# A change to a kernel

A Trainium2 kernel in raw Bass. Each change is traced through the code before it is run; then its result is given, and at the end why.

## The inputs

The reference program's inputs, by name, type and shape:

~~~text
L0_attn_x: float32 [2, 1024, 128]
L0_attn_Wq_down: float32 [128, 1024]
L0_attn_Wk_down: float32 [128, 1024]
L0_attn_Wv_down: float32 [128, 1024]
L0_attn_Wq_up_c: float32 [64, 4]
L0_attn_Wq_up_e: float32 [64, 4]
L0_attn_Wk_up_c: float32 [64, 4]
L0_attn_Wk_up_e: float32 [64, 4]
L0_attn_Wv_up: float32 [64, 8]
L0_attn_Wc: float32 [128, 128]
L0_ffn_gate_w: float32 [8, 128]
L0_ffn_expert_bias: float32 [8]
L0_ffn_w_up: float32 [8, 176, 128]
L0_ffn_w_down: float32 [8, 128, 176]
L0_ffn_shared_w_up: float32 [176, 128]
L0_ffn_shared_w_down: float32 [128, 176]
L1_attn_Wq: float32 [128, 128]
L1_attn_bq: float32 [128]
L1_attn_Wk: float32 [128, 128]
L1_attn_bk: float32 [128]
L1_attn_Wv: float32 [128, 128]
L1_attn_bv: float32 [128]
L1_attn_Wo: float32 [128, 128]
L1_attn_bo: float32 [128]
L1_ffn_w_router: float32 [128]
L1_ffn_W_qkv: float32 [384, 128]
L1_ffn_W_out: float32 [128, 128]
L1_ffn_g1: float32 [128]
L1_ffn_g2: float32 [128]
L1_ffn_W1: float32 [341, 128]
L1_ffn_W2: float32 [341, 128]
L1_ffn_W3: float32 [128, 341]
~~~

## The kernel

This version passes the check below. Parts that the changes do not touch are left out, as marked.

~~~python
from contextlib import ExitStack
import numpy as np
from concourse import mybir
F32 = mybir.dt.float32
BF16 = mybir.dt.bfloat16
ACT = mybir.ActivationFunctionType
ALU = mybir.AluOpType
AX = mybir.AxisListType
P = 128
B, T, C = 2, 1024, 128
H, DH, LAT = 16, 8, 64
TILES = B * T // P
CHUNKS = 4
TC = TILES // CHUNKS
CW = TC * P
G = 4
NG = B * H // G
KT = T // P
E, HID, HH = 8, 176, 88
TOP = 64
DFF, FC = 341, 3
SCALE = 1.0 / float(np.sqrt(DH))
LN_EPS, RMS_EPS = 1e-5, 1e-6
NEG = -1e30
Q_PARTS = (0, 0, 1, 1, 0, 2)
K_PARTS = (0, 1, 0, 1, 2, 0)
NPROD = len(Q_PARTS)
STACK = DH * NPROD
STACK_M = STACK + 3
VW = DH + 1
JOBS = KT * G
class Plan:
    def __init__(self, causal):
        self.causal = causal
        self.steps = [(qh, kt) for qh in range(2) for kt in range(4 * qh + 4 if causal else KT)]
        self.n = len(self.steps)
        self.jobs = [(qt, j) for qt in range(KT) for j in range(G)]
        job_cost = [self.keys(qt) // P for qt, _ in self.jobs]
        step_cost = [4 - self.skipped(qh, kt) // P for qh, kt in self.steps]
        self.beside, at, done = [], 0, 0.0
        for i in range(self.n):
            done += step_cost[i] * sum(job_cost) / sum(step_cost)
            upto = at
            while upto < JOBS and (sum(job_cost[:upto + 1]) <= done + 1e-6 or i == self.n - 1):
                upto += 1
            self.beside.append(list(range(at, upto)))
            at = upto
        self.half = next(i for i, (qh, _) in enumerate(self.steps) if qh == 1)
        first_max = next(i for i, b in enumerate(self.beside) if JOBS // 2 - 1 in b)
        self.small = {1: "max1", 2: "out1", self.half + 1: "out0",
                      max(self.half + 2, first_max + 2): "max0"}
        assert len(self.small) == 4 and max(self.small) < self.n
    def keys(self, qt):
        return (qt + 1) * P if self.causal else T
    def skipped(self, qh, kt):
        return max(0, kt * P - qh * 512) if self.causal else 0
    def diagonal(self, qh, kt):
        return self.causal and kt * P >= qh * 512
PLANS = (Plan(True), Plan(False))
NORMS = {("ln0", 1): 0, ("post0", 0): 1, ("post0", 1): 2, ("post1", 0): 3, ("post1", 1): 4,
         ("post2", 0): 5, ("post2", 1): 6, ("post3", 0): 7}
ADDS = {"post0": 0, "post1": 1, "post2": 2, "post3": 3}
TURNED = {"ln0": 0, "post0": 1, "post1": 2}
def norms_before(name, half, c):
    return CHUNKS * NORMS[name, half] + c
def adds_before(name, c):
    return CHUNKS * ADDS[name] + c
def turned_before(name, c):
    return CHUNKS * TURNED[name] + c
UNITS = E + 1
UP_BANK = (1, 3)
def unit(u):
    return u // E * UNITS + u % E + 1
def expert(v):
    if not 0 <= v < CHUNKS * UNITS or v % UNITS == 0:
        return None
    return v // UNITS * E + v % UNITS - 1
TURN = {"max1": 0, "out1": 1, "out0": 2, "max0": 3}
def turn(kind, n, first=False):
    if first:
        return {"max1": 1, "out0": 2, "max0": 3}[kind]
    return 4 * n + TURN[kind]
def periods(eng, emit, last=NG - 1):
    emit(0, 0, 0, True, False)
    with eng.Fori(0, (NG - 2) // 2) as i:
        emit(2 * i + 1, 1, i, False, False)
        emit(2 * i + 2, 0, i + 1, False, False)
    emit(NG - 1, 1, NG // 2 - 1, False, True)
def build(nc, a, out):
    ctx = ExitStack()
    with ctx:
        sems = {}
        def sb(name, shape, dt=F32):
            return ctx.enter_context(nc.sbuf_tensor(name, shape, dt))
        def sem(name):
            if name not in sems:
                sems[name] = ctx.enter_context(nc.semaphore(name))
            return sems[name]
        def dram(name, shape, dt):
            return nc.dram_tensor(name, shape, dt, kind="Internal").ap()
        X = sb("X", [P, TILES, C])
        XN = sb("XN", [P, TILES, C])
        XNT = sb("XNT", [P, TILES * P])
        TMP = sb("TMP", [P, TILES, C])
        Y = sb("Y", [P, KT, NG, G * DH])
        YB = Y[:, :, :, :].rearrange("p k n d -> p (k n d)").rearrange("p (t c) -> p t c", t=TILES)
        YT = sb("YT", [P, TILES * P])
        bn = sb("bn", [P, TILES, 6])
        mv = sb("mv", [P, TILES, 2])
        veps = sb("veps", [P, TILES])
        rstd = sb("rstd", [P, TILES])
        neg_half = sb("neg_half", [P, TILES])
        ident = sb("ident", [P, P])
        masks = sb("masks", [P, 2, P])
        ident_bf = sb("ident_bf", [P, P], BF16)
        mask_bf = sb("mask_bf", [P, 2, P], BF16)
        ones_row = sb("ones_row", [1, P])
        rope = TMP[:, :, :].rearrange("p t c -> p (t c)").rearrange("p (a t) -> p a t", a=2)
        arena = sb("arena", [P, 6144])
        down = arena[0:LAT, :].rearrange("p (s h c) -> p s h c", s=3, h=H)
# ... lines 121 to 130 left out
        SQ, TQ = (sb(n, [P, 2, G, T], BF16) for n in ("SQ", "TQ"))
        SK, TK = (sb(n, [P, 2, G // 2, T], BF16) for n in ("SK", "TK"))
        VS = sb("VS", [P, 2, KT, G, VW])
# ... lines 134 to 140 left out
        OS = sb("OS", [P, 2, 512])
# ... lines 142 to 153 left out
        erank = sb("erank", [P, TILES, E])
        esel = sb("esel", [P, TILES, E])
        pick = sb("pick", [3 * E, E])
        pick_bf = sb("pick_bf", [3 * E, E], BF16)
        arena_bf = arena[:, :].bitcast(BF16)
        xsT = arena_bf[:, 0:2 * CW].rearrange("p (u q) -> p u q", u=2)
        eout = arena_bf[:, 2 * CW:4 * CW].rearrange("p (u q) -> p u q", u=2)
        hrelu = arena_bf[0:HH, 4 * CW:8 * CW].rearrange("p (u k q) -> p u k q", u=2, k=2)
        hsq = arena_bf[0:HH, 8 * CW:12 * CW].rearrange("p (u k q) -> p u k q", u=2, k=2)
# ... lines 163 to 168 left out
        ps = ctx.enter_context(nc.psum_tensor("ps", [P, 8, 512], F32))
        def bank(i, n=1):
            return ps[:, i:i + n, :].rearrange("p a b -> p (a b)")
        split_d = [dram(f"split{i}", [2, B, 3, P, T], BF16) for i in range(2)]
        stack_d = [dram(f"stack{i}", [2, NG, 2, P, T], BF16) for i in range(2)]
        nmax_d = [dram(f"nmaxd{i}", [2, 2, 48, P], BF16) for i in range(2)]
        score_d = dram("score_d", [TILES, P], F32)
        FF = ffn_buffers(sb, full, rest, XNT, TMP, YT, arena)
# ... lines 177 to 197 left out
            def restack(L, w):
                b, side = w // 2, w % 2
                sp.wait_ge(sem(f"split_done{L}"), w + 1)
                sp.dma_start(split_d[L][side, b].rearrange("k p t -> p k t"), parts[:, w, :, :])\
                    .then_inc(sem(f"split_out{L}{w}"), 16)
            def products(L, w):
                b, side = w // 2, w % 2
                sp.wait_ge(sem(f"split_out{L}{w}"), 16)
                rows = stack_d[L][side, NG // 2 * b:NG // 2 * (b + 1)]\
                    .rearrange("g r (e s) t -> (g r e) s t", e=2)
                for i, k in enumerate((Q_PARTS, K_PARTS)[side]):
                    sp.dma_start(rows[:, DH * i:DH * (i + 1), :],
                                 split_d[L][side, b, k].rearrange("(h d) t -> h d t", d=DH))\
                        .then_inc(sem(f"stacked{L}{b}"), 16)
            def load_first(L, n, par):
                for side, dst in ((0, SQ), (1, SK)):
                    for e in range(2):
                        heads = slice(e, G, 2) if side == 0 else slice(0, G // 2)
                        sp.dma_start(dst[64 * e:64 * e + STACK, par, heads, :],
                                     stack_d[L][side, n, :, 64 * e:64 * e + STACK, :]
                                     .rearrange("r s t -> s r t")).then_inc(sem(f"first_in{L}{par}"), 16)
            def load_second(L, n, par):
                for side, dst in ((0, TQ), (1, TK)):
                    for e in range(2):
                        heads = slice(e, G, 2) if side == 0 else slice(0, G // 2)
                        sp.dma_start(dst[64 * e:64 * e + STACK, par, heads, :],
                                     stack_d[L][side, n, :, 64 * e:64 * e + STACK, :]
                                     .rearrange("r s t -> s r t")).then_inc(sem(f"second_in{L}{par}"), 16)
                sp.dma_start(VS[:, par].rearrange("p k j v -> p (k j v)"),
                             Vx[:, n].rearrange("p k j v -> p (k j v)")).then_inc(sem(f"second_in{L}{par}"), 16)
            def place_max(L, turns, n, par, qh):
                sp.wait_ge(sem(f"small_done{L}"), turns + 1)
                sp.dma_start(nmax_d[L][par, qh], nmaxT[:, par, qh, :]).then_inc(sem(f"max_out{L}{qh}"), 16)
                sp.wait_ge(sem(f"max_out{L}{qh}"), 16 * (n + 1))
                for e in range(2):
                    sp.dma_start(TQ[64 * e + STACK:64 * e + STACK_M, par, e:G:2, 512 * qh:512 * qh + 512],
                                 nmax_d[L][par, qh, 24 * e:24 * e + 24, :]
                                 .rearrange("(i r q) t -> i r (q t)", i=3, r=2))\
                        .then_inc(sem(f"max_in{L}{qh}"), 16)
# ... lines 237 to 254 left out
                def period(n, par, first=False, more_first=True, more_second=True, last=False):
                    if more_first:
                        sp.wait_ge(sem(f"rowmax{L}"), JOBS * (n + 1))
                        load_first(L, n + 2, par)
                    if not first and more_second:
                        sp.wait_ge(sem(f"pv{L}"), plan.n * n)
                        load_second(L, n + 1, 1 - par)
                    place_max(L, turn("max1", n, first), n, par, 1)
                    if not last:
                        place_max(L, turn("max0", n, first), n + 1, 1 - par, 0)
# ... lines 265 to 282 left out
        def _(pool):
# ... lines 284 to 292 left out
            def inv_std(name, c, half):
                done, k = sem("norm_rstd"), norms_before(name, half, c)
                t = slice(TC * c, TC * c + TC)
                pool.wait_ge(sem("norm_stats"), k + 1)
                pool.tensor_scalar(veps[:, t], mv[:, t, 1], LN_EPS, None, ALU.add).then_inc(done, 1)
                pool.wait_ge(done, 2 * k + 1)
                pool.tensor_tensor(rstd[:, t], veps[:, t], neg_half[:, t], ALU.pow).then_inc(done, 1)
            def residual(name, c):
                pool.wait_ge(sem("normed"), TC * (norms_before(name, 0, c) + 1))
                t = slice(TC * c, TC * c + TC)
                pool.tensor_tensor(X[:, t, :], X[:, t, :], TMP[:, t, :], ALU.add)\
                    .then_inc(sem("x_added"), 1)
            def post(name, more):
                for c in range(CHUNKS):
                    inv_std(name, c, 0)
                for c in range(CHUNKS):
                    residual(name, c)
                if more:
                    for c in range(CHUNKS):
                        inv_std(name, c, 1)
            no_score = zeros[:, 0:E].unsqueeze(1).to_broadcast([P, TILES, E])
            def split(L):
                for w in range(4):
                    pool.wait_ge(sem(f"part0_{L}"), w + 1)
                    pool.tensor_tensor(rest[:, w % 2, :], full[:, w % 2, :], parts[:, w, 0, :],
                                       ALU.subtract).then_inc(sem(f"rest_{L}"), 1)
# ... lines 319 to 353 left out
            for c in range(CHUNKS):
                pool.wait_ge(sem("hrelu"), UNITS * c + 1)
                if c:
                    pool.wait_ge(sem("shared_ps"), c)
                pool.tensor_tensor(hs2, hs, hs, ALU.mult).then_inc(sem("shared_sq"), 1)
            post("post1", True)
            split(1)
            split_max(1)
            post("post2", True)
            for i in range(2):
                pool.wait_ge(sem(f"ssq{i}"), 1)
                pool.tensor_scalar(FF["small"][:, 2 * i:2 * i + 1], FF["ssq"][:, i:i + 1], 1.0 / C, RMS_EPS,
                                   ALU.mult, ALU.add).then_inc(sem(f"rms{i}"), 1)
                pool.wait_ge(sem(f"rms{i}"), 1)
                pool.tensor_tensor(FF["small"][:, 2 * i + 1:2 * i + 2], FF["small"][:, 2 * i:2 * i + 1],
# ... lines 369 to 371 left out
        def _(act):
            act.wait_ge(sem("const_in"), 32)
            act.activation(ident_bf[:, :], ident[:, :], ACT.Copy).then_inc(sem("act_const"), 1)
            act.activation(mask_bf[:, :, :], masks[:, :, :], ACT.Copy).then_inc(sem("act_const"), 1)
            def to_xnT(name):
                for c in range(CHUNKS):
                    act.wait_ge(sem("xnT_ps"), turned_before(name, c) + 1)
                    act.activation(XNT[:, CW * c:CW * c + CW], bank(c), ACT.Copy)\
                        .then_inc(sem("xnT"), 1)
            def project(L):
                def q_or_k(w):
                    act.wait_ge(sem(f"qk_ps{L}"), w + 1)
                    if w >= 2:
                        act.wait_ge(sem(f"split_done{L}"), w - 1)
                    act.activation(full[:, w % 2, :], bank(QK_BANK[w], 2), ACT.Identity,
                                   bias=bqk[:, w % 2:w % 2 + 1]).then_inc(sem(f"qk_full{L}"), 1)
                def part(w, k):
                    act.wait_ge(sem(f"qk_full{L}" if k == 0 else f"rest_{L}"), w + 1)
                    act.activation(parts[:, w, k, :], (full, rest)[k][:, w % 2, :], ACT.Copy)\
                        .then_inc(sem(f"part{k}_{L}"), 1)
                def values(b):
                    act.wait_ge(sem(f"v_ps{L}"), b + 1)
                    v = bank(V_BANK[b], 2).rearrange("p (k g j d) -> p k g j d", k=KT, g=G, j=G)
                    for g in range(G):
                        act.activation(Vx[:, G * b + g, :, :, 0:DH], v[:, :, g], ACT.Copy)\
                            .then_inc(sem(f"v_done{L}"), 1)
                for b in range(B):
# ... lines 399 to 405 left out
            def attend(L, plan):
                exps, pv, ev = sem(f"exp{L}"), sem(f"pv{L}"), sem(f"out_copied{L}")
                def copy_out(qh, turns, n_pv):
                    act.wait_ge(pv, n_pv)
                    act.activation(OS[:, qh, :], bank(6), ACT.Copy).then_inc(ev, 1)
                def period(n, par, rounds, first, last):
                    for s, (qh, kt) in enumerate(plan.steps):
                        c0 = plan.skipped(qh, kt)
                        for j in range(G):
                            act.wait_ge(sem(f"second_ps{L}"), (plan.n * n + s) * G + j + 1)
                            if j == 0 and not (first and s < 2):
                                act.wait_ge(pv, plan.n * n + s - 1)
                            act.activation(probs[:, s % 2, j, c0:512], ps[:, 4 + j % 2, c0:512],
                                           ACT.Exp, scale=SCALE).then_inc(exps, 1)
                        if s == 0 and not first:
                            copy_out(1, None, plan.n * n)
                        if s == plan.half:
                            copy_out(0, None, plan.n * n + plan.half)
                periods(act, period)
                copy_out(1, None, plan.n * NG)
            def copy_yT(L):
                for c in range(CHUNKS):
                    act.wait_ge(sem(f"yT_ps{L}"), c + 1)
                    act.activation(YT[:, CW * c:CW * c + CW], bank(c), ACT.Copy).then_inc(sem(f"yT{L}"), 1)
            to_xnT("ln0")
            project(0)
            act.wait_ge(sem("later_in"), 16 * LATER)
            act.activation(moe_b[:, 0:E * HID], moe_f[:, 0:E * HID], ACT.Copy).then_inc(sem("moe_bf"), 1)
            act.activation(moe_b[0:HH, E * HID:], moe_f[0:HH, E * HID:], ACT.Copy).then_inc(sem("moe_bf"), 1)
            act.wait_ge(sem("moe_bf"), 2)
            act.activation(pick_bf[:, :], pick[:, :], ACT.Copy).then_inc(sem("moe_bf"), 1)
            attend(0, PLANS[0])
            copy_yT(0)
            to_xnT("post0")
            act.wait_ge(sem("gate_ps"), 1)
            act.activation(esc[:, :, :].rearrange("p t e -> p (t e)"), bank(7)[:, 0:TILES * E], ACT.Exp, scale=-1.0)\
                .then_inc(sem("gate_exp"), 1)
            for i in range(B):
                act.wait_ge(sem("esc3T_ps"), i + 1)
                act.activation(esc3T[:, T * i:T * i + T], bank(5 + i).bitcast(BF16)[0:3 * E, :], ACT.Copy)\
                    .then_inc(sem("esc3T"), 1)
            def relu(v):
                c, s = divmod(v, UNITS)
                act.wait_ge(sem("up_ps"), v + 1)
                if s == 0:
                    if c:
                        act.wait_ge(sem("shared_sq"), c)
                    dst = hs
                else:
                    u = expert(v)
                    if u >= 2:
                        act.wait_ge(sem("hsq"), u - 1)
                    dst = hrelu[:, u % 2]
                act.activation(dst, ps[0:HH, UP_BANK[v % 2]:UP_BANK[v % 2] + 2, :], ACT.Relu)\
                    .then_inc(sem("hrelu"), 1)
            def masked_out(u):
                c, e = divmod(u, E)
                act.wait_ge(sem("down_ps"), u + 1)
                if u >= 2:
                    act.wait_ge(sem("eacc"), u - 1)
                for t in range(TC):
                    i = TC * c + t
                    act.activation(eout[:, u % 2, P * t:P * t + P], ps[:, 5 + u % 2, P * t:P * t + P], ACT.Copy,
                                   scale=esel[:, i, e:e + 1]).then_inc(sem("eout"), 1)
            act.wait_ge(sem("esel"), 1)
            for i in range(CHUNKS * UNITS + 6):
                if i < CHUNKS * UNITS:
                    relu(i)
                u = expert(i - 3)
                if u is not None:
                    masked_out(u)
                u = expert(i - 5)
                if u is not None and u % E == E - 1:
                    c = u // E
                    act.wait_ge(sem("eacc"), u + 1)
                    act.activation(YB[:, TC * c:TC * c + TC, :], bank(7).rearrange("p (t c) -> p t c", t=TC),
                                   ACT.Copy).then_inc(sem("moe_out"), 1)
            to_xnT("post1")
            project(1)
            attend(1, PLANS[1])
            copy_yT(1)
            act_ffn(act, sem, bank, ps, FF)
        @block.vector
        def _(dve):
            def moments(name, half, c, src):
                st, k = sem("norm_bn"), norms_before(name, half, c)
                for t in range(TC):
                    dve.bn_stats(bn[:, TC * c + t, :], src(c, t)).then_inc(st, 1)
                for t in range(TC):
                    dve.wait_ge(st, TC * k + t + 1)
                    ins = dve.bn_aggr(mv[:, TC * c + t, :], bn[:, TC * c + t, :])
                ins.then_inc(sem("norm_stats"), 1)
            def norm(name, half, c, src, dst):
                dve.wait_ge(sem("norm_rstd"), 2 * norms_before(name, half, c) + 2)
                for t in range(TC):
                    i = TC * c + t
                    dve.tensor_scalar(dst[:, i, :], src(c, t), mv[:, i, 0:1], rstd[:, i:i + 1],
                                      ALU.subtract, ALU.mult).then_inc(sem("normed"), 1)
            def x_tile(c, t):
                return X[:, TC * c + t, :]
            def ps_tile(c, t):
                return ps[:, 4 + c, P * t:P * t + P]
            def yb_tile(c, t):
                return YB[:, TC * c + t, :]
            def post(name, ready, src, more):
                for c in range(CHUNKS):
                    dve.wait_ge(sem(ready), c + 1)
                    moments(name, 0, c, src)
                for c in range(CHUNKS):
                    norm(name, 0, c, src, TMP)
                if more:
                    for c in range(CHUNKS):
                        dve.wait_ge(sem("x_added"), adds_before(name, c) + 1)
                        moments(name, 1, c, x_tile)
                    for c in range(CHUNKS):
                        norm(name, 1, c, x_tile, XN)
            def last_part(L, w):
                dve.wait_ge(sem(f"part1_{L}"), w + 1)
                dve.tensor_tensor(parts[:, w, 2, :], rest[:, w % 2, :], parts[:, w, 1, :], ALU.subtract)\
                    .then_inc(sem(f"split_done{L}"), 1)
            def rotate(w):
                step = sem("rotated")
                dve.wait_ge(sem("qk_ps0"), w + 1)
                if w >= 2:
                    dve.wait_ge(sem("split_done0"), w - 1)
                dve.tensor_tensor(full[:, w % 2, :], bank(QK_BANK[w], 2), rope[:, 0, :], ALU.mult)\
                    .then_inc(step, 1)
                dve.tensor_tensor(rest[:, w % 2, :], bank(QK_BANK[w] + 2, 2), rope[:, 1, :], ALU.mult)\
                    .then_inc(step, 1)
                dve.wait_ge(step, 2 * w + 2)
                dve.tensor_tensor(full[:, w % 2, :], full[:, w % 2, :], rest[:, w % 2, :], ALU.add)\
                    .then_inc(sem("qk_full0"), 1)
            def attend(L, plan):
                maxed, small = sem(f"rowmax{L}"), sem(f"small_done{L}")
                def row_max(n, par, jj):
                    qt, j = plan.jobs[jj]
                    pair, e = divmod(j, 2)
                    dve.wait_ge(sem(f"first_ps{L}"), JOBS * n + jj + 1)
                    dve.tensor_reduce(nmax[:, par, qt // 4, e, 4 * pair + qt % 4:4 * pair + qt % 4 + 1],
                                      bank(2 * e, 2)[:, 0:plan.keys(qt)], AX.X, ALU.max, negate=True)\
                        .then_inc(maxed, 1)
                def copy_max(turns, par, qh):
                    dve.wait_ge(sem(f"small_ps{L}"), turns + 1)
                    dve.tensor_copy(nmaxT[:, par, qh, :], bank(7).bitcast(BF16)[0:48, 0:P]).then_inc(small, 1)
                def normalise(turns, n, qh):
                    dve.wait_ge(sem(f"small_ps{L}"), turns + 1)
                    o = bank(7).rearrange("p (x v) -> p x v", v=32)
                    dve.reciprocal(rden[:, qh, :], o[:, :, DH]).then_inc(sem(f"rden{L}"), 1)
                    dve.wait_ge(sem(f"rden{L}"), 2 * n + qh + 1)
                    dve.tensor_tensor(Y[:, 4 * qh:4 * qh + 4, n, :].rearrange("p k (j d) -> p k j d", j=G),
                                      o[:, :, 0:DH].rearrange("p (k j) d -> p k j d", j=G),
                                      rden[:, qh, :].rearrange("p (k j) -> p k j", j=G).unsqueeze(3)
                                      .to_broadcast([P, 4, G, DH]), ALU.mult)\
                        .then_inc(small, 1)
                for jj in range(JOBS):
                    row_max(0, 0, jj)
                copy_max(0, 0, 0)
                def period(n, par, rounds, first, last):
                    for s in range(plan.n):
                        if not last:
                            for jj in plan.beside[s]:
                                row_max(n + 1, 1 - par, jj)
                        kind = plan.small.get(s)
                        if kind == "max1":
                            copy_max(turn(kind, n, first), par, 1)
                        if kind == "max0" and not last:
                            copy_max(turn(kind, n, first), 1 - par, 0)
                        if kind == "out0":
                            normalise(turn(kind, n, first), n, 0)
                        if kind == "out1" and not first:
                            normalise(turn(kind, n, first), n - 1, 1)
                periods(dve, period)
                normalise(turn("max0", NG - 1), NG - 1, 1)
            dve.wait_ge(sem("w0_in"), 64)
            for q in (0, 2):
                plain = ups[:, q, 4:8].rearrange("p (i k) -> p i k", k=2)
                turned = ups[:, q + 1, 4:8].rearrange("p (i k) -> p i k", k=2)
                dve.memset(ups[:, q + 1, 0:4], 0.0).then_inc(sem("ups_rot"), 1)
                dve.tensor_scalar(turned[:, :, 0], plain[:, :, 1], -1.0, None, ALU.mult).then_inc(sem("ups_rot"), 1)
                dve.tensor_copy(turned[:, :, 1], plain[:, :, 0]).then_inc(sem("ups_rot"), 1)
            dve.wait_ge(sem("folded_ps"), 1)
# ... lines 587 to 603 left out
            rotate(3)
            last_part(0, 2)
            last_part(0, 3)
            attend(0, PLANS[0])
            post("post0", "branch_ps0", ps_tile, True)
            step = sem("route")
            sc, bi = esc[:, :, :], ebi[:, :, :]
            mine = bi.unsqueeze(3).to_broadcast([P, TILES, E, E])
            theirs = bi.unsqueeze(2).to_broadcast([P, TILES, E, E])
            x0, x1 = cmp[:, 0], cmp[:, 1]
            bias = ebias[:, :].unsqueeze(1).to_broadcast([P, TILES, E])
            before = before8[:, :, :].unsqueeze(1).to_broadcast([P, TILES, E, E])
            dve.wait_ge(sem("gate_exp"), 1)
            dve.tensor_scalar(sc, sc, 1.0, None, ALU.add).then_inc(step, 1)
            dve.wait_ge(step, 1)
            dve.reciprocal(sc, sc).then_inc(step, 1)
            dve.wait_ge(step, 2)
            dve.tensor_tensor(bi, sc, bias, ALU.add).then_inc(step, 1)
            dve.wait_ge(step, 3)
            dve.tensor_tensor(x1, theirs, mine, ALU.is_equal).then_inc(step, 1)
            dve.tensor_tensor(x0, theirs, mine, ALU.is_gt).then_inc(step, 1)
            dve.wait_ge(step, 4)
            dve.tensor_tensor(x1, x1, before, ALU.mult).then_inc(step, 1)
            dve.wait_ge(step, 6)
            dve.tensor_tensor(x0, x0, x1, ALU.add).then_inc(step, 1)
            dve.wait_ge(step, 7)
            dve.tensor_reduce(erank[:, :, :], x0, AX.X, ALU.add).then_inc(step, 1)
            dve.wait_ge(step, 8)
            dve.tensor_scalar(esel[:, :, :], erank[:, :, :], 1.5, None, ALU.is_lt).then_inc(sem("esel"), 1)
            def scale_in(u):
                c, e = divmod(u, E)
                dve.wait_ge(sem("score_ps"), u + 1)
                if u >= 2:
                    dve.wait_ge(sem("up_ps"), unit(u - 2) + 1)
                dve.tensor_tensor(xsT[:, u % 2, :], XNT[:, CW * c:CW * c + CW], bank(0), ALU.mult)\
                    .then_inc(sem("xsT"), 1)
            def square(u):
                dve.wait_ge(sem("hrelu"), unit(u) + 1)
                if u >= 2:
                    dve.wait_ge(sem("down_ps"), u - 1)
                dve.tensor_tensor(hsq[:, u % 2], hrelu[:, u % 2], hrelu[:, u % 2], ALU.mult)\
                    .then_inc(sem("hsq"), 1)
            for i in range(-2, CHUNKS * UNITS + 2):
                if expert(i + 2) is not None:
                    scale_in(expert(i + 2))
                if expert(i - 1) is not None:
                    square(expert(i - 1))
            post("post1", "moe_out", yb_tile, True)
            last_order = (0, 1, 2, 3)
            for w in last_order:
                last_part(1, w)
            attend(1, PLANS[1])
            post("post2", "branch_ps1", ps_tile, True)
            dve_ffn(dve, sem, bank, ps, FF, XN, YB)
            post("post3", "ffn_out", yb_tile, False)
        @block.tensor
        def _(pe):
            def transpose_xn(name):
                for c in range(CHUNKS):
                    pe.wait_ge(sem("normed"), TC * (norms_before(name, 1, c) + 1))
                    for t in range(TC):
                        ins = pe.transpose(ps[:, c, P * t:P * t + P], XN[:, TC * c + t, :], ident[:, :])
                    ins.then_inc(sem("xnT_ps"), 1)
            def project(L, xn):
                def q_or_k(w):
                    b, side = divmod(w, 2)
                    pe.wait_ge(sem("xnT"), turned_before(xn, 2 * b + 2))
                    if w == 2:
                        pe.wait_ge(sem(f"qk_full{L}"), 2)
                    if w == 3:
                        pe.wait_ge(sem(f"v_done{L}"), 4)
                    for r in range(2 - L):
                        for c in range(2):
                            ins = pe.matmul(ps[:, QK_BANK[w] + 2 * r + c, :], wqk[L][:, side, r, :],
                                            XNT[:, T * b + CW * c:T * b + CW * c + CW], start=True, stop=True)
                    ins.then_inc(sem(f"qk_ps{L}"), 1)
                def values(b):
                    pe.wait_ge(sem(f"qk_full{L}"), 2 * b + 1)
                    for k in range(KT):
                        o = bank(V_BANK[b], 2)[:, P * k:P * k + P]
                        ins = pe.matmul(o, XNT[:, T * b + P * k:T * b + P * k + P], wv[L][:, :],
                                        start=True, stop=not L)
                        if L:
                            ins = pe.matmul(o, ones_row[:, :], bvo[:, 0, :], start=False, stop=True)
                    ins.then_inc(sem(f"v_ps{L}"), 1)
                for b in range(B):
                    if b == 0:
                        pe.wait_ge(sem("xnT"), turned_before(xn, CHUNKS))
                    q_or_k(2 * b)
                    q_or_k(2 * b + 1)
                    values(b)
            def attend(L, plan):
                first, second, pv, small = (sem(f"{k}{L}") for k in ("first_ps", "second_ps", "pv", "small_ps"))
                exps, maxed, small_done = sem(f"exp{L}"), sem(f"rowmax{L}"), sem(f"small_done{L}")
                def first_job(n, par, rounds, jj, prologue=False):
                    qt, j = plan.jobs[jj]
                    pair, e = divmod(j, 2)
                    if jj == 0:
                        pe.wait_ge(sem(f"first_in{L}{par}"), 64 * (rounds + 1))
                    if not (prologue and jj < 2):
                        pe.wait_ge(maxed, JOBS * n + jj - 1)
                    keys = plan.keys(qt)
                    for k0 in range(0, keys, 512):
                        k1 = min(keys, k0 + 512)
                        masked = plan.causal and k1 == keys
                        ins = pe.matmul(ps[:, 2 * e + k0 // 512, 0:k1 - k0],
                                        SQ[:, par, j, P * qt:P * qt + P], SK[:, par, pair, k0:k1],
                                        start=True, stop=not masked)
                        if masked:
                            ins = pe.matmul(ps[:, 2 * e + k0 // 512, k1 - k0 - P:k1 - k0],
                                            ident_bf[:, :], mask_bf[:, 0, :], start=False, stop=True)
                    ins.then_inc(first, 1)
                def scores(n, par, rounds, s, j, begin):
                    qh, kt = plan.steps[s]
                    pair, e = divmod(j, 2)
                    c0 = plan.skipped(qh, kt)
                    if s == 0 and j == 0:
                        pe.wait_ge(sem(f"second_in{L}{par}"), 80 * (rounds + 1))
                    if kt == 0 and j == 0:
                        pe.wait_ge(sem(f"max_in{L}{qh}"), 32 * (n + 1))
                    if not (begin and s == 0 and j < 2):
                        pe.wait_ge(exps, (plan.n * n + s) * G + j - 1)
                    diagonal = plan.diagonal(qh, kt)
                    ins = pe.matmul(ps[:, 4 + e, c0:512], TK[:, par, pair, P * kt:P * kt + P],
                                    TQ[:, par, j, 512 * qh + c0:512 * qh + 512],
                                    start=True, stop=not diagonal)
                    if diagonal:
                        ins = pe.matmul(ps[:, 4 + e, c0:c0 + P], ident_bf[:, :], mask_bf[:, 1, :],
                                        start=False, stop=True)
                    ins.then_inc(second, 1)
                def times_values(n, par, s, begin):
                    qh, kt = plan.steps[s]
                    c0 = plan.skipped(qh, kt)
                    pe.wait_ge(exps, (plan.n * n + s + 1) * G)
                    if kt == 0 and not (begin and qh == 0):
                        pe.wait_ge(sem(f"out_copied{L}"), 2 * n + qh)
                    end = s == plan.n - 1 or plan.steps[s + 1][0] != qh
                    for j in range(G):
                        ins = pe.matmul(ps[32 * j:32 * j + VW, 6, c0:512], VS[:, par, kt, j, :],
                                        probs[:, s % 2, j, c0:512], start=(kt == 0), stop=end)
                    ins.then_inc(pv, 1)
                def max_rows(turns, n, par, qh, begin=False):
                    if not begin:
                        pe.wait_ge(small_done, turns)
                    pe.wait_ge(sem(f"max3_{L}"), 8 * n + 4 * qh + 4)
                    pe.transpose(bank(7).bitcast(BF16)[:, 0:P], nmax3_cols[:, par, qh, :], ident_bf[:, :])\
                        .then_inc(small, 1)
                def out_rows(turns, n, qh):
                    pe.wait_ge(small_done, turns)
                    pe.wait_ge(sem(f"out_copied{L}"), 2 * n + qh + 1)
                    for q in range(4):
                        ins = pe.transpose(ps[:, 7, P * q:P * q + P], OS[:, qh, P * q:P * q + P], ident[:, :])
                    ins.then_inc(small, 1)
# ... lines 757 to 759 left out
                def period(n, par, rounds, begin, last):
                    for s in range(plan.n):
                        beside = [] if last else plan.beside[s]
                        for j in range(G):
                            scores(n, par, rounds, s, j, begin)
                            for jj in beside[len(beside) * j // G:len(beside) * (j + 1) // G]:
                                first_job(n + 1, 1 - par, rounds + par, jj)
                        if s:
                            times_values(n, par, s - 1, begin)
                        elif not begin:
                            times_values(n - 1, 1 - par, plan.n - 1, False)
                        kind = plan.small.get(s)
                        if kind == "max1":
                            max_rows(turn(kind, n, begin), n, par, 1)
                        if kind == "max0" and not last:
                            max_rows(turn(kind, n, begin), n + 1, 1 - par, 0)
                        if kind == "out0":
                            out_rows(turn(kind, n, begin), n, 0)
                        if kind == "out1" and not begin:
                            out_rows(turn(kind, n, begin), n - 1, 1)
                periods(pe, period)
                times_values(NG - 1, 1, plan.n - 1, False)
                out_rows(turn("max0", NG - 1), NG - 1, 1)
            def project_out(L):
                pe.wait_ge(sem(f"small_done{L}"), 4 * NG)
                for c in range(CHUNKS):
                    for t in range(TC):
                        b, k = divmod(TC * c + t, KT)
                        ins = pe.transpose(ps[:, c, P * t:P * t + P],
                                           Y[:, k, G * b:G * b + G, :].rearrange("p g d -> p (g d)"), ident[:, :])
                    ins.then_inc(sem(f"yT_ps{L}"), 1)
                for c in range(CHUNKS):
                    pe.wait_ge(sem(f"yT{L}"), c + 1)
                    for t in range(TC):
                        o = ps[:, 4 + c, P * t:P * t + P]
                        ins = pe.matmul(o, YT[:, CW * c + P * t:CW * c + P * t + P], wo[L][:, :],
                                        start=True, stop=not L)
                        if L:
                            ins = pe.matmul(o, ones_row[:, :], bvo[:, 1, :], start=False, stop=True)
# ... lines 799 to 810 left out
            pe.wait_ge(sem("folded"), 3)
            transpose_xn("ln0")
            project(0, "ln0")
            pe.wait_ge(sem("act_const"), 2)
            pe.wait_ge(sem("qk_full0"), 4)
            pe.wait_ge(sem("v_done0"), 8)
            attend(0, PLANS[0])
            pe.wait_ge(sem("later_in"), 16 * LATER)
            project_out(0)
            transpose_xn("post0")
            pe.wait_ge(sem("xnT"), turned_before("post0", CHUNKS))
            for i in range(TILES):
                ins = pe.matmul(ps[:, 7, E * i:E * i + E], XNT[:, P * i:P * i + P], gateT[:, :],
                                start=True, stop=True)
            ins.then_inc(sem("gate_ps"), 1)
            pe.wait_ge(sem("score3"), 5)
            for i in range(B):
                for t in range(KT):
                    ins = pe.transpose(bank(5 + i).bitcast(BF16)[0:3 * E, P * t:P * t + P],
                                       esc3[:, KT * i + t].rearrange("p e i -> p (e i)"), ident_bf[:, :])
                ins.then_inc(sem("esc3T_ps"), 1)
            pe.wait_ge(sem("moe_bf"), 3)
            pe.wait_ge(sem("esc3T"), B)
            def spread_score(u):
                c, e = divmod(u, E)
                if u:
                    pe.wait_ge(sem("xsT"), u)
                pe.matmul(ps[:, 0, :], pick_bf[:, e:e + 1].to_broadcast([3 * E, P]), esc3T[:, CW * c:CW * c + CW],
                          start=True, stop=True).then_inc(sem("score_ps"), 1)
            def up(v):
                c, s = divmod(v, UNITS)
                if s:
                    pe.wait_ge(sem("xsT"), expert(v) + 1)
                if v >= 2:
                    pe.wait_ge(sem("hrelu"), v - 1)
                for k in range(2):
                    if s == 0:
                        w, x = supT[:, HH * k:HH * k + HH], XNT[:, CW * c:CW * c + CW]
                    else:
                        w, x = wup_bf[:, s - 1, HH * k:HH * k + HH], xsT[:, expert(v) % 2, :]
                    ins = pe.matmul(ps[0:HH, UP_BANK[v % 2] + k, :], w, x, start=True, stop=True)
                ins.then_inc(sem("up_ps"), 1)
            def expert_down(u):
                c, e = divmod(u, E)
                pe.wait_ge(sem("hsq"), u + 1)
                if u >= 2:
                    pe.wait_ge(sem("eout"), TC * (u - 1))
                for t in range(TC):
                    for k in range(2):
                        ins = pe.matmul(ps[:, 5 + u % 2, P * t:P * t + P], hsq[:, u % 2, k, P * t:P * t + P],
                                        wdn_bf[:, e, k, :], start=(k == 0), stop=(k == 1))
                ins.then_inc(sem("down_ps"), 1)
            def add_up(u):
                c, e = divmod(u, E)
                if e == E // 2:
                    pe.wait_ge(sem("shared_sq"), c + 1)
                    for t in range(TC):
                        for k in range(2):
                            ins = pe.matmul(ps[:, 7, P * t:P * t + P], hs2[:, k, P * t:P * t + P], sdnT[:, k, :],
                                            start=False, stop=False)
                    ins.then_inc(sem("shared_ps"), 1)
                pe.wait_ge(sem("eout"), TC * (u + 1))
                if e == 0 and c:
                    pe.wait_ge(sem("moe_out"), c)
                pe.matmul(ps[:, 7, :], ident_bf[:, :], eout[:, u % 2, :], start=(e == 0), stop=(e == E - 1))\
                    .then_inc(sem("eacc"), 1)
            for i in range(-2, CHUNKS * UNITS + 4):
                if 0 <= i < CHUNKS * UNITS:
                    up(i)
                if expert(i + 2) is not None:
                    spread_score(expert(i + 2))
                if expert(i - 2) is not None:
                    expert_down(expert(i - 2))
                if expert(i - 4) is not None:
                    add_up(expert(i - 4))
            transpose_xn("post1")
            project(1, "post1")
            pe.wait_ge(sem("qk_full1"), 4)
            pe.wait_ge(sem("v_done1"), 8)
            attend(1, PLANS[1])
            project_out(1)
            pe_ffn(pe, sem, bank, ps, FF, XN, ident)
QK_BANK = (0, 4, 4, 0)
V_BANK = (0, 4)
POOL_CONSTS = 10
FFN_INPUTS = ("wr", "iota", "offset", "tri", "g1", "g2", "qkvT", "woutT", "w1T", "w2T", "w3T",
              "headmask", "mask2")
LATER = 15 + len(FFN_INPUTS)
def ffn_buffers(sb, full, rest, XNT, TMP, YT, arena):
    f = dict(
        wr=sb("wr", [P, C]), iota=sb("iota", [P, P]), offset=sb("offset", [P, TILES]),
        tri=sb("tri", [P, P]), g1=sb("g1", [P, C]), g2=sb("g2", [P, C]), qkvT=sb("qkvT", [C, 3 * C]),
        woutT=sb("woutT", [C, C]), w1T=sb("w1T", [C, FC * P]), w2T=sb("w2T", [C, FC * P]),
        w3T=sb("w3T", [P, FC, C]), headmask=sb("headmask", [P, H]), mask2=sb("mask2", [P, P]),
        score=sb("score", [P, TILES]), scoreT=sb("scoreT", [TILES, P]), count=sb("count", [P, TILES, 4]),
        rank=sb("rank", [P, TILES]), nsel=sb("nsel", [P, TILES]), slot=sb("slot", [P, TILES]),
        ssq=sb("ssq", [P, 2]), small=sb("small", [P, 4]),
        smax=sb("smax", [P, H]), sden=sb("sden", [P, H]),
    )
    f = {k: v[:] if len(v.shape) == 1 else v[(slice(None),) * len(v.shape)] for k, v in f.items()}
    f["score_row"] = full[:, :, :].rearrange("p a t -> p (a t)")
    for k, name in enumerate(("xs", "h", "hT", "qT", "kT", "v", "o", "oT", "x2", "xp")):
        f[name] = arena[:, P * (8 + k):P * (9 + k)]
    f["ga"], f["gb"] = arena[:, 0:FC * P], arena[:, FC * P:2 * FC * P]
# ... lines 915 to 919 left out
    f["pT"] = rest[:, :, :].rearrange("p a t -> p (a t)").rearrange("p (h q) -> p h q", h=H)
    return f
def dve_ffn(dve, sem, bank, ps, f, XN, YB):
    step = sem("ffn_dve")
    n = [0]
    def link(ins):
        n[0] += 1
        ins.then_inc(step, 1)
        dve.wait_ge(step, n[0])
    for t in range(TILES):
        if t % TC == 0:
            dve.wait_ge(sem("normed"), TC * (norms_before("post2", 1, t // TC) + 1))
        if t:
            dve.wait_ge(sem("score"), t)
        dve.tensor_tensor_reduce(out=f["junk"][:, 0:C], in0=XN[:, t, :], in1=f["wr"], scale=1.0, scalar=0.0,
                                 op0=ALU.mult, op1=ALU.add, accum_out=f["score"][:, t:t + 1])\
            .then_inc(sem("score"), 1)
    dve.wait_ge(sem("score_in"), 16)
    dve.wait_ge(sem("score"), TILES)
    for t in range(TILES):
        b, k = divmod(t, KT)
        row = f["score_row"][:, T * b:T * b + T]
        mine = f["score"][:, t:t + 1]
        cnt = f["count"]
        own = slice(P * k, P * k + P)
        if k:
            link(dve.tensor_scalar(f["junk"][:, 0:P * k], row[:, 0:P * k], mine, None, ALU.is_ge, ALU.add,
                                   accum_out=cnt[:, t, 0:1]))
        if k < KT - 1:
            link(dve.tensor_scalar(f["junk"][:, P * k + P:T], row[:, P * k + P:T], mine, None, ALU.is_gt,
                                   ALU.add, accum_out=cnt[:, t, 1:2]))
        link(dve.tensor_scalar(f["junk"][:, own], row[:, own], mine, None, ALU.is_gt, ALU.add,
                               accum_out=cnt[:, t, 2:3]))
        link(dve.scalar_tensor_tensor(out=f["junk"][:, own], in0=row[:, own], scalar=mine, in1=f["tri"],
                                      op0=ALU.is_equal, op1=ALU.mult, accum_out=cnt[:, t, 3:4]))
    link(dve.tensor_reduce(f["rank"], f["count"], AX.X, ALU.add))
    link(dve.tensor_scalar(f["nsel"], f["rank"], TOP - 0.5, None, ALU.is_gt))
    link(dve.scalar_tensor_tensor(out=f["slot"], in0=f["nsel"], scalar=4096.0, in1=f["rank"],
                                  op0=ALU.mult, op1=ALU.add))
    link(dve.tensor_tensor(f["slot"], f["slot"], f["offset"], ALU.add))
    dve.tensor_tensor(f["sel"], f["iota"].unsqueeze(1).to_broadcast([P, TILES, P]),
                      f["slot"].unsqueeze(2).to_broadcast([P, TILES, P]), ALU.is_equal)\
        .then_inc(sem("sel"), 1)
    def rms(i, src, gain):
        dve.tensor_tensor_reduce(out=f["h"], in0=src, in1=src, scale=1.0, scalar=0.0, op0=ALU.mult,
                                 op1=ALU.add, accum_out=f["ssq"][:, i:i + 1]).then_inc(sem(f"ssq{i}"), 1)
        dve.wait_ge(sem(f"rms{i}"), 2)
        dve.scalar_tensor_tensor(out=f["h"], in0=src, scalar=f["small"][:, 2 * i + 1:2 * i + 2], in1=gain,
                                 op0=ALU.mult, op1=ALU.mult).then_inc(sem(f"rows{i}"), 1)
    dve.wait_ge(sem("xs_ps"), 1)
    link(dve.tensor_copy(f["xs"], ps[:, 0, 0:C]))
    rms(0, f["xs"], f["g1"])
    dve.wait_ge(sem("qT"), 1)
    dve.tensor_tensor(f["qm"], f["qT"].unsqueeze(1).to_broadcast([P, H, P]),
                      f["headmask"].unsqueeze(2).to_broadcast([P, H, P]), ALU.mult).then_inc(sem("qm"), 1)
    dve.wait_ge(sem("s_ps"), 1)
    link(dve.tensor_tensor(f["s"], bank(0, 4).rearrange("p (h k) -> p h k", h=H),
# ... lines 977 to 984 left out
    dve.tensor_tensor(f["o"].rearrange("p (h d) -> p h d", h=H), ps[:, 0, 0:C].rearrange("p (h d) -> p h d", h=H),
                      f["sden"].unsqueeze(2).to_broadcast([P, H, DH]), ALU.mult).then_inc(sem("o"), 1)
    dve.wait_ge(sem("attn_ps"), 1)
    link(dve.tensor_tensor(f["x2"], f["xs"], ps[:, 2, 0:C], ALU.add))
# ... lines 989 to 992 left out
    link(dve.tensor_tensor(f["ga"], f["ga"], bank(4)[:, 0:FC * P], ALU.mult))
    dve.tensor_tensor(f["gb"], f["ga"], bank(5)[:, 0:FC * P], ALU.mult).then_inc(sem("gb"), 1)
    dve.wait_ge(sem("ff_ps"), 1)
    dve.tensor_tensor(f["xp"], f["x2"], ps[:, 6, 0:C], ALU.add).then_inc(sem("xp"), 1)
# ... lines 997 to 1005 left out
def act_ffn(act, sem, bank, ps, f):
    def copy(dst, src, wait, done, func=ACT.Copy, scale=1.0):
        act.wait_ge(sem(wait), 1)
        act.activation(dst, src, func, scale=scale).then_inc(sem(done), 1)
    copy(f["scoreT"], ps[0:TILES, 0, 0:P], "scoreT_ps", "scoreT")
    for c in range(CHUNKS):
        act.wait_ge(sem("selT_ps"), c + 1)
        act.activation(f["selT"][:, CW * c:CW * c + CW], bank(4 + c), ACT.Copy).then_inc(sem("selT"), 1)
    copy(f["hT"], ps[:, 1, 0:P], "hT_ps0", "hT0")
    copy(f["qT"], ps[:, 2, 0:P], "qkv_ps", "qT")
    copy(f["kT"], ps[:, 2, P:2 * P], "qkv_ps", "kT")
    copy(f["v"], ps[:, 2, 2 * P:3 * P], "qkv_ps", "v")
    act.wait_ge(sem("s_shifted"), 1)
    act.activation(f["s"], f["s"], ACT.Exp, scale=SCALE).then_inc(sem("s_exp"), 1)
    for c in range(4):
        act.wait_ge(sem("pT_ps"), c + 1)
# ... lines 1022 to 1032 left out
        ins = pe.matmul(ps[:, 0, 0:C], f["sel"][:, t, :], XN[:, t, :], start=(t == 0), stop=(t == TILES - 1))
# ... lines 1034 to 1048 left out
        ins = pe.matmul(bank(0, 4)[:, P * h:P * h + P], f["qm"][:, h, :], f["kT"], start=True, stop=True)
# ... lines 1050 to 1058 left out
        ins = pe.matmul(ps[:, 0, DH * h:DH * h + DH], f["pT"][:, h, :], f["v"][:, DH * h:DH * h + DH],
                        start=True, stop=True)
# ... lines 1061 to 1071 left out
        ins = pe.matmul(ps[:, 5, P * k:P * k + P], f["w2T"][:, P * k:P * k + P], f["hT"], start=True, stop=True)
# ... lines 1073 to 1075 left out
        ins = pe.matmul(ps[:, 6, 0:C], f["gb"][:, P * k:P * k + P], f["w3T"][:, k, :], start=(k == 0),
                        stop=(k == FC - 1))
# ... lines 1078 to 1085 left out
    def c(x):
        return np.ascontiguousarray(x)
    def rows(x):
        return c(np.broadcast_to(x, (P, x.shape[-1])))
# ... lines 1090 to 1099 left out
    after = k[None, :] > k[:, None]
# ... lines 1101 to 1134 left out
def kernel(**inputs):
    import concourse.bacc as bacc
    from concourse.bass_utils import run_bass_kernel_spmd
    arrays = layouts({name: np.asarray(v) for name, v in inputs.items()})
    nc = bacc.Bacc("TRN2", target_bir_lowering=False, num_devices=1)
    a = {name: nc.dram_tensor(name + "_in", v.shape, mybir.dt.from_np(v.dtype), kind="ExternalInput").ap()
         for name, v in arrays.items()}
    out = nc.dram_tensor("out", (B * T, C), F32, kind="ExternalOutput").ap()
    build(nc, a, out)
    got = run_bass_kernel_spmd(nc, [{name + "_in": v for name, v in arrays.items()}], core_ids=[0])
    return got.results[0]["out"].reshape(B, T, C)
~~~

## The check

Each version is built for the chip and then run in the instruction-level simulator with its race detector on. The run must end, and the outputs must be finite and agree with the reference within bounds. A version can fail by a data race, a semaphore race, a deadlock, NaN or inf, wrong values, a read of memory that it has not written, or a refusal by the build. The simulator fills memory that was never written with NaN and refuses most reads of bytes that still belong to an earlier tile.

## Change 1, to the kernel above

~~~diff
--- before.py
+++ after.py
@@ -75,6 +75,8 @@
     if not 0 <= v < CHUNKS * UNITS or v % UNITS == 0:
         return None
     return v // UNITS * E + v % UNITS - 1
+def masked_by_dve(u):
+    return u % 4 == 3
 TURN = {"max1": 0, "out1": 1, "out0": 2, "max0": 3}
 def turn(kind, n, first=False):
     if first:
@@ -464,15 +466,15 @@
                 if u >= 2:
                     act.wait_ge(sem("eacc"), u - 1)
                 for t in range(TC):
-                    i = TC * c + t
-                    act.activation(eout[:, u % 2, P * t:P * t + P], ps[:, 5 + u % 2, P * t:P * t + P], ACT.Copy,
-                                   scale=esel[:, i, e:e + 1]).then_inc(sem("eout"), 1)
+                    ins = act.activation(eout[:, u % 2, P * t:P * t + P], ps[:, 5 + u % 2, P * t:P * t + P],
+                                         ACT.Copy, scale=esel[:, TC * c + t, e:e + 1])
+                ins.then_inc(sem("eout_act"), 1)
             act.wait_ge(sem("esel"), 1)
             for i in range(CHUNKS * UNITS + 6):
                 if i < CHUNKS * UNITS:
                     relu(i)
                 u = expert(i - 3)
-                if u is not None:
+                if u is not None and not masked_by_dve(u):
                     masked_out(u)
                 u = expert(i - 5)
                 if u is not None and u % E == E - 1:
@@ -643,11 +645,23 @@
                     dve.wait_ge(sem("down_ps"), u - 1)
                 dve.tensor_tensor(hsq[:, u % 2], hrelu[:, u % 2], hrelu[:, u % 2], ALU.mult)\
                     .then_inc(sem("hsq"), 1)
-            for i in range(-2, CHUNKS * UNITS + 2):
+            def masked_out(u):
+                c, e = divmod(u, E)
+                dve.wait_ge(sem("down_ps"), u + 1)
+                if u >= 2:
+                    dve.wait_ge(sem("eacc"), u - 1)
+                dve.tensor_tensor(eout[:, u % 2, :].rearrange("p (t c) -> p t c", t=TC),
+                                  bank(5 + u % 2).rearrange("p (t c) -> p t c", t=TC),
+                                  esel[:, TC * c:TC * c + TC, e:e + 1].to_broadcast([P, TC, C]), ALU.mult)\
+                    .then_inc(sem("eout_dve"), 1)
+            for i in range(-2, CHUNKS * UNITS + 4):
                 if expert(i + 2) is not None:
                     scale_in(expert(i + 2))
                 if expert(i - 1) is not None:
                     square(expert(i - 1))
+                u = expert(i - 3)
+                if u is not None and masked_by_dve(u):
+                    masked_out(u)
             post("post1", "moe_out", yb_tile, True)
             last_order = (0, 1, 2, 3)
             for w in last_order:
@@ -850,11 +864,16 @@
                         w, x = wup_bf[:, s - 1, HH * k:HH * k + HH], xsT[:, expert(v) % 2, :]
                     ins = pe.matmul(ps[0:HH, UP_BANK[v % 2] + k, :], w, x, start=True, stop=True)
                 ins.then_inc(sem("up_ps"), 1)
+            def wait_masked(u):
+                if masked_by_dve(u):
+                    pe.wait_ge(sem("eout_dve"), (u + 1) // 4)
+                else:
+                    pe.wait_ge(sem("eout_act"), u + 1 - (u + 1) // 4)
             def expert_down(u):
                 c, e = divmod(u, E)
                 pe.wait_ge(sem("hsq"), u + 1)
                 if u >= 2:
-                    pe.wait_ge(sem("eout"), TC * (u - 1))
+                    wait_masked(u - 2)
                 for t in range(TC):
                     for k in range(2):
                         ins = pe.matmul(ps[:, 5 + u % 2, P * t:P * t + P], hsq[:, u % 2, k, P * t:P * t + P],
@@ -869,7 +888,7 @@
                             ins = pe.matmul(ps[:, 7, P * t:P * t + P], hs2[:, k, P * t:P * t + P], sdnT[:, k, :],
                                             start=False, stop=False)
                     ins.then_inc(sem("shared_ps"), 1)
-                pe.wait_ge(sem("eout"), TC * (u + 1))
+                wait_masked(u)
                 if e == 0 and c:
                     pe.wait_ge(sem("moe_out"), c)
                 pe.matmul(ps[:, 7, :], ident_bf[:, :], eout[:, u % 2, :], start=(e == 0), stop=(e == E - 1))\
~~~

### Trace

1. The diff, hunk by hunk.
- Hunk 1 adds `masked_by_dve(u)`, true for `u % 4 == 3`: u = 3, 7, ..., 31 (e = 3 or 7).
- Hunk 2: ScalarE's `masked_out` keeps four activations, with one increment of `eout_act` on the last, and skips the VectorE experts. It touches `eout`, banks 5/6 and `esel`.
- Hunk 3: a new VectorE `masked_out` reads `bank(5 + u % 2)` and `esel`, writes `eout[:, u % 2]` and increments `eout_dve`. The loop grows to `range(-2, 40)`.
- Hunk 4: `wait_masked`, used in `expert_down` for u − 2.
- Hunk 5: `wait_masked(u)` in `add_up`.

2. Counts. `eout_dve` after expert u = 3, 7, 31 is 1, 2, 8, and `(u + 1) // 4` gives 1, 2, 8. For `eout_act`, the number of ScalarE experts up to u is 1, 2, 3 for u = 0, 1, 2, then 4 for u = 4, 13 for u = 16 and 24 for u = 30. The formula `u + 1 - (u + 1) // 4` gives 1, 2, 3, 5 − 1 = 4, 17 − 4 = 13, 31 − 7 = 24. Each semaphore has one incrementing engine. The last expert, u = 31, has v = 35 and needs i = 38, inside `range(-2, 40)`. The counts match.

3. Legality of the new `tensor_tensor`. One input is PSUM `[P, 4, 128]` fp32, the other is SBUF `esel` broadcast to `[P, TC, C]`, and the output is bf16 SBUF of 512 columns seen as `[P, 4, 128]`. The Trainium skill, PSUM — Partial Sum Buffer, allows VectorE at most one tensor input from PSUM; this has one. Tile t is scaled by `esel[:, TC * c + t, e]`, the same value as the ScalarE form. No space is added.

4. Does `esel` reach VectorE's new read in order? It is written by `dve.tensor_scalar(esel[:, :, :], erank..., ALU.is_lt).then_inc(sem("esel"), 1)`. ScalarE has `act.wait_ge(sem("esel"), 1)`; VectorE has no such wait. The Trainium skill, VectorE: DVE Perf Modes, warns that a same-engine read-after-write is not made safe by the drain, so a chain is needed. `masked_out(3)` waits `down_ps >= 4`. `expert_down(3)` runs `wait_masked(1)`, that is `eout_act >= 2`, before its matmuls. Those increments come from ScalarE activations issued after its `esel` wait. The write therefore completes before the read, through ScalarE and TensorE.

5. Banks 5/6. Does `expert_down(u)` overwrite the bank before expert u − 2 is read out? For u = 5: `wait_masked(3)` is `eout_dve >= 1`, fired on completion of the single VectorE read of bank 6. For u = 3: `eout_act >= 2`. That increment now sits on the fourth activation of expert 1 only. The PSUM page states that the ScalarE and VectorE queues are strict FIFO and that an engine-attached increment fires on completion; the three earlier activations were issued ahead of it on that queue. Completion in order is not stated outright there, which leaves a small doubt, the same form as `bn_aggr` with `ins.then_inc` after a loop.

6. Can VectorE and ScalarE meet in one bank? All VectorE experts are odd and use bank 6. VectorE reads expert 3 after `down_ps >= 4`, which follows ScalarE's read of expert 1. ScalarE reads expert 5 after `down_ps >= 6`, which follows `eout_dve >= 1`. Expert 4 on ScalarE uses bank 5. TensorE meanwhile writes banks 0 to 5 and 7, never bank 6 until `wait_masked(3)`. The readers of bank 6 alternate strictly.

7. `eout[:, 1]`. VectorE's write for u = 3 waits `eacc >= 2`, the matmul of `add_up(1)` that read the slot; that matmul itself waited for ScalarE's write of expert 1. ScalarE's write for u = 5 waits `eacc >= 4`, `add_up(3)`, which waited `eout_dve >= 1`. Both write-after-read and write-after-write are covered.

8. Deadlock. With v = unit(u), TensorE runs `expert_down` at i = v + 2 and `add_up` at i = v + 4. VectorE runs `masked_out` last in iteration i = v + 3, after `scale_in(expert(i + 2))` and `square(expert(i - 1))`.
- u = 3, v = 4, VectorE i = 7. `expert(9)` is None, so there is no `scale_in`. `square(expert(6))` = `square(5)` needs `hrelu >= 7` and `down_ps >= 4`, from TensorE i = 6. `masked_out(3)` needs `down_ps >= 4` (i = 6) and `eacc >= 2` (`add_up(1)`, v = 2, i = 6).
- TensorE first needs `eout_dve >= 1` in `expert_down(5)` at i = 8, and again in `add_up(3)` at i = 8. Before that in i = 8, `up(8)` needs `xsT >= 8` (VectorE i = 6), and `spread_score(8)` needs `xsT >= 8`. `expert_down(5)` needs `hsq >= 6` from VectorE i = 7. Nothing VectorE does up to i = 7 needs TensorE i = 8.
- u = 7, v = 8, VectorE i = 11. `scale_in(expert(13))` = `scale_in(11)` needs `score_ps >= 12` from TensorE i = 11, and `up_ps >= 12` from `up(11)`. TensorE at i ≤ 11 needs masked experts only up to `add_up(expert(7))` = u = 6, which comes after `spread_score(11)` and is ScalarE's. `wait_masked(7)` first appears in `add_up(7)` at i = 12; `expert_down(9)` follows at i = 13. In i = 12, `spread_score(12)` needs `xsT >= 12` from VectorE i = 11. `masked_out(7)` needs `eacc >= 6`, `add_up(5)` at i = 10. No cycle.
- u = 11, v = 13, VectorE i = 16: needs `down_ps >= 12` (i = 15) and `eacc >= 10` (`add_up(9)`, v = 11, i = 15); it is needed at TensorE i = 17.
- u = 31, VectorE i = 38: needs `down_ps >= 32` (i = 37) and `eacc >= 30` (v = 33, i = 37); `add_up(31)` is at i = 39, inside TensorE's range.

9. Waits lost on ScalarE. For skipped experts ScalarE drops `down_ps >= u + 1` and `eacc >= u - 1`. Did they guard anything else? `relu` carries its own `up_ps`, `hsq` and `shared_sq` waits. The `YB` copy waits `eacc >= u + 1`. After the loop, `to_xnT("post1")` follows the copy for u = 31, which waited `eacc >= 32` and so follows `eout_dve >= 8`. Later TensorE writes to bank 6 in `project(1, "post1")` come after `add_up(31)`, which waited for the last VectorE read.

10. The old name `eout`. The printed lines no longer wait on `sem("eout")`. Parts of act_ffn, attend, dve_ffn, ffn_buffers, pe_ffn, project and split_max are left out and are not judged.

11. Weighing. The counts agree, no wait cycle appears, and banks 5/6 and `eout` stay ordered. The riskiest new access is VectorE's read of `esel` with no wait of its own, closed by `act.wait_ge(sem("esel"), 1)`, then `wait_masked(u - 2)` in `expert_down`, then `dve.wait_ge(sem("down_ps"), u + 1)`. The single increment on the fourth activation is the lesser risk. The version is expected to pass.

Verdict before the run: it passes the check (chance of passing: 88 in 100).

### Result

The version passed the check.

## Why change 1 passed

A near version failed with a data race:

~~~text
PsumBankConflict: PSUM bank conflict (core 0): DVE READ(ps) and the earlier Activation READ(ps) both use PSUM bank 5, partitions 0-31, and nothing orders them: the earlier instruction is Activation instruction #443 and engine DVE is only synchronized with Activation instructions through #440.
Prior Instruction I-1846 : ACT Activation out=[dt.bfloat16@arena_set+1152:[[12288, 128], [1, 128]]] in=[dt.float32@ps_set+2688:[[4096, 128], [1, 128]], 0, dt.float32@esel_set+8:[[128, 128], [1, 1]], 0] func=ActivationFunctionType.Copy  update:S[eout01]++1
[cut]
~~~

From that version to this one (the hunks that bear on the fault; one other is left out):

~~~diff
--- before.py
+++ after.py
@@ -76,4 +76,6 @@
         return None
     return v // UNITS * E + v % UNITS - 1
+def masked_by_dve(u):
+    return u % 4 == 3
 TURN = {"max1": 0, "out1": 1, "out0": 2, "max0": 3}
 def turn(kind, n, first=False):
@@ -464,7 +466,8 @@
                 if u >= 2:
                     act.wait_ge(sem("eacc"), u - 1)
-                for t in range(2):
-                    act.activation(eout[:, u % 2, P * t:P * t + P], ps[:, 5 + u % 2, P * t:P * t + P], ACT.Copy,
-                                   scale=esel[:, TC * c + t, e:e + 1]).then_inc(sem("eout01"), 1)
+                for t in range(TC):
+                    ins = act.activation(eout[:, u % 2, P * t:P * t + P], ps[:, 5 + u % 2, P * t:P * t + P],
+                                         ACT.Copy, scale=esel[:, TC * c + t, e:e + 1])
+                ins.then_inc(sem("eout_act"), 1)
             act.wait_ge(sem("esel"), 1)
             for i in range(CHUNKS * UNITS + 6):
@@ -472,5 +475,5 @@
                     relu(i)
                 u = expert(i - 3)
-                if u is not None:
+                if u is not None and not masked_by_dve(u):
                     masked_out(u)
                 u = expert(i - 5)
@@ -648,9 +651,8 @@
                 if u >= 2:
                     dve.wait_ge(sem("eacc"), u - 1)
-                t = slice(2, TC)
-                dve.tensor_tensor(eout[:, u % 2, :].rearrange("p (t c) -> p t c", t=TC)[:, t],
-                                  bank(5 + u % 2).rearrange("p (t c) -> p t c", t=TC)[:, t],
-                                  esel[:, TC * c + 2:TC * c + TC, e:e + 1].to_broadcast([P, 2, C]), ALU.mult)\
-                    .then_inc(sem("eout23"), 1)
+                dve.tensor_tensor(eout[:, u % 2, :].rearrange("p (t c) -> p t c", t=TC),
+                                  bank(5 + u % 2).rearrange("p (t c) -> p t c", t=TC),
+                                  esel[:, TC * c:TC * c + TC, e:e + 1].to_broadcast([P, TC, C]), ALU.mult)\
+                    .then_inc(sem("eout_dve"), 1)
             for i in range(-2, CHUNKS * UNITS + 4):
                 if expert(i + 2) is not None:
@@ -658,6 +660,7 @@
                 if expert(i - 1) is not None:
                     square(expert(i - 1))
-                if expert(i - 3) is not None:
-                    masked_out(expert(i - 3))
+                u = expert(i - 3)
+                if u is not None and masked_by_dve(u):
+                    masked_out(u)
             post("post1", "moe_out", yb_tile, True)
             last_order = (0, 1, 2, 3)
@@ -862,10 +865,14 @@
                     ins = pe.matmul(ps[0:HH, UP_BANK[v % 2] + k, :], w, x, start=True, stop=True)
                 ins.then_inc(sem("up_ps"), 1)
+            def wait_masked(u):
+                if masked_by_dve(u):
+                    pe.wait_ge(sem("eout_dve"), (u + 1) // 4)
+                else:
+                    pe.wait_ge(sem("eout_act"), u + 1 - (u + 1) // 4)
             def expert_down(u):
                 c, e = divmod(u, E)
                 pe.wait_ge(sem("hsq"), u + 1)
                 if u >= 2:
-                    pe.wait_ge(sem("eout01"), 2 * (u - 1))
-                    pe.wait_ge(sem("eout23"), u - 1)
+                    wait_masked(u - 2)
                 for t in range(TC):
                     for k in range(2):
~~~

The easiest place to break is two engines reading one PSUM bank. The deciding rule is in the Trainium skill, PSUM — Partial Sum Buffer: two engines on one bank and quadrant at once collide, reads against reads and disjoint columns included. The message applies the same rule.

The near version split each expert's bank by tile. ScalarE read `for t in range(2)`, VectorE read `t = slice(2, TC)`, both released by `down_ps >= u + 1` and nothing between them. The message names an Activation read of bank 5 updating `eout01`. Offset 2688 is 5 × 512 + 128, tile 1, and `esel` offset 8 is tile 1, e = 0: expert 0. The VectorE side is cut; it is likely that version's `masked_out(0)`.

This version gives a whole expert to one engine through `masked_by_dve(u)`. Of the expert banks 5 and 6, VectorE reads only bank 6 here (u = 3, 7, ..., 31). `wait_masked(u - 2)` in `expert_down` orders the handover: `eout_act >= 2` precedes the write of expert 3, and `eout_dve >= 1` precedes the write of expert 5. Each reader then waits on `down_ps`. The original kernel was safe because ScalarE alone read these expert outputs.

The pass comes from the simulator; the chip was not run.

The trace in hindsight. Step 6 decided it: one reader per bank, alternating through `wait_masked` and `down_ps`; steps 2 and 5 supplied the counts.

Step 6's phrase "never bank 6 until `wait_masked(3)`" is loose: it holds, as its "meanwhile" implies, only from the end of `expert_down(3)` on. `expert_down(1)` and `expert_down(3)` write bank 6 earlier; the next write after expert 3's, in `expert_down(5)`, waits for `wait_masked(3)`.

Step 9 has a false phrase: `project(1, "post1")` does not write bank 6. With L = 1, `for r in range(2 - L)` runs once, so `QK_BANK` and `V_BANK` lead only to banks 0, 1, 4 and 5. The next printed writes of bank 6 are those of `times_values` in `attend(1, PLANS[1])`, which also follow `add_up(31)` on TensorE, so the conclusion stands.

The result settles two doubts for the simulator only: the single `eout_act` increment on the fourth activation (step 5) and the indirect order on `esel` (step 4). Step 10 rested on left-out lines and said so; the run ended, so no hidden wait on the old `eout` semaphore blocked it.

To carry over. When PSUM evacuation is shared between ScalarE and VectorE, check that each bank and quadrant has one reading engine at a time, since disjoint columns do not separate them. Follow the semaphore chain from one engine's last read, through the TensorE rewrite, to the other engine's first read.
